# A change to a kernel

A Trainium2 kernel in raw Bass. Each change is traced through the code before it is run; then its result is given, and at the end why.

## The inputs

From the reference program:

~~~python
kernel_name = 'mk_flamingo_gated_d1_seqx_r4_1cbab5'
~~~

The reference program's inputs, by name, type and shape:

~~~text
x: float32 [2, 1024, 256]
ctx_1024: float32 [2, 64, 256]
g_xattn: float32 [1]
g_ffn: float32 [1]
L0_xattn_Wq: float32 [256, 1024]
L0_xattn_Wk: float32 [256, 1024]
L0_xattn_Wv: float32 [256, 1024]
L0_xattn_Wo: float32 [1024, 256]
L0_xattn_bo: float32 [256]
L0_ffn_gate_w: float32 [256, 8]
L0_ffn_w1: float32 [8, 256, 1024]
L0_ffn_b1: float32 [8, 1024]
L0_ffn_w2: float32 [8, 1024, 256]
L0_ffn_b2: float32 [8, 256]
~~~

## The kernel

This version passes the check below. Parts that the changes do not touch are left out, as marked.

~~~python
import concourse.bass as bass
from concourse import mybir
from contextlib import ExitStack
def gated_cross_attention_moe_kernel(nc, x, ctx_tokens, g_xattn, g_ffn, Wq, Wk, Wv, Wo, bo,
                                     gate_w, w1, b1, w2, b2, out):
    f32 = mybir.dt.float32
    f32r = mybir.dt.float32r
    u32 = mybir.dt.uint32
    i32 = mybir.dt.int32
    ALU = mybir.AluOpType
    ACT = mybir.ActivationFunctionType
    AX = mybir.AxisListType.X
    ds = bass.ds
    P = 128
    B, S, D = x.shape
    M = ctx_tokens.shape[1]
    HD = Wq.shape[1]
    DH = 64
    H = HD // DH
    E, _, F = w1.shape
    TOP = 2
    NT = B * S // P
    TB = S // P
    KD = D // P
    NP = HD // P
    NF = F // P
    HM = H * M
    CH = 512
    NCH = S // CH
    BANK = 512
    NQ = B * TOP
    SCALE = DH ** -0.5
    EPS = 1e-5
    LEAD, LAG = 2, 3
    assert 2 * DH == P and 2 * M == P and B * M == P and TOP == 2 and NCH == 2 and KD == 2
    x_rows = x.rearrange("b (p t) d -> p b t d", t=TB)
    out_rows = out.rearrange("(b p t) d -> p b t d", b=B, t=TB)
    cursor = [(nc.sbuf_base + 63) // 64 * 64]
    def place(name, shape, dtype=f32, at=None):
        size = 4
        for n in shape[1:]:
            size *= n
        offset = cursor[0] if at is None else at[0]
        t = nc.alloc_sbuf_tensor_at(name, shape, dtype, offset=offset)
        (cursor if at is None else at)[0] = offset + (size + 31) // 32 * 32
        return t
    xt = place("xt", [P, NT, D])
    ident = place("ident", [P, P])
# ... lines 49 to 76 left out
    share = place("share", [P, TOP])
    mix = place("mix", [P, TOP + 1, E])
    b1T = place("b1T", [P, E, NF])
    b2T = place("b2T", [P, E, KD])
    b1m = place("b1m", [P, TOP, NF, E])
    b2m = place("b2m", [P, KD, E])
    ones_row = place("ones_row", [1, P])
    iota = place("iota", [P, E])
    b1sel = place("b1sel", [P, B, TOP, NF])
    b2sel = place("b2sel", [P, B, KD])
    swt = place("swt", [P, NQ])
    bo_row = place("bo_row", [1, D])
    warm_w = place("warm_w", [P, P])
    warm = place("warm", [1, 2])
    cursor[0] = (cursor[0] + 63) // 64 * 64
    first = [cursor[0]]
    wq_sb = place("wq_sb", [P, KD, HD], at=first)
    wk_sb = place("wk_sb", [P, KD, HD], at=first)
    wv_sb = place("wv_sb", [P, KD, HD], at=first)
    wo_sb = place("wo_sb", [P, NP, D], at=first)
    wqT = place("wqT", [P, NP, D], at=first)
    kT_sb = place("kT_sb", [P, NP, B, M], at=first)
    vT_sb = place("vT_sb", [P, NP, B, M], at=first)
    ctx_sb = place("ctx_sb", [P, D], at=first)
    ctxT = place("ctxT", [P, KD, P], at=first)
    first2 = [cursor[0]]
    stage_w1 = [place("stage_w1_0", [P, KD, F], at=first2)]
    stage_w2 = [place("stage_w2_0", [P, NF, D], at=first2)]
    w1_hi = [place("w1_hi_0", [P, KD, F], f32r, at=first2)]
    w1_lo = [place("w1_lo_0", [P, KD, F], f32r, at=first2)]
    w2_hi = [place("w2_hi_0", [P, NF, D], f32r, at=first2)]
    w2_lo = [place("w2_lo_0", [P, NF, D], f32r, at=first2)]
    first3 = [first2[0]]
    oT = place("oT", [P, KD, S], at=first2)
# ... lines 111 to 130 left out
    w1_lo.append(place("w1_lo_1", [P, KD, F], f32r, at=second2))
    w2_hi.append(place("w2_hi_1", [P, NF, D], f32r, at=second2))
    w2_lo.append(place("w2_lo_1", [P, NF, D], f32r, at=second2))
    gel = place("gel", [P, 4, CH], at=sx_home)
    h_hi = place("h_hi", [P, 4, CH], f32r, at=second2)
    h_lo = place("h_lo", [P, 4, CH], f32r, at=third)
    assert second2[0] <= third[0] and third[0] <= second[0]
    def as_f32(ap):
        return ap.bitcast(f32)
    stack = ExitStack()
    with stack:
        ps = stack.enter_context(nc.psum_tensor("ps", [P, 8, BANK], f32))
        def sem(name):
            return stack.enter_context(nc.semaphore(name))
        ld_ctx, ld_wv, ld_wo = (sem("ld_" + n) for n in ("ctx", "wv", "wo"))
        ld_wq = [sem(f"ld_wq_{i}") for i in range(2)]
        ld_wk = [sem(f"ld_wk_{i}") for i in range(2)]
        ld_x = [sem(f"ld_x_{i}") for i in range(3)]
        ld_g, ld_bo, ld_gate, ld_b12 = sem("ld_g"), sem("ld_bo"), sem("ld_gate"), sem("ld_b12")
        ident_ready, zeros_ready, rows_ready = sem("ident_ready"), sem("zeros_ready"), sem("rows_ready")
        warm_ready, guess_ready = sem("warm_ready"), sem("guess_ready")
        tanh_done, tg_spread, tg_ready = sem("tanh_done"), sem("tg_spread"), sem("tg_ready")
        grp_done, grp_act, grp_dve = sem("grp_done"), sem("grp_act"), sem("grp_dve")
        grp_hi = sem("grp_hi")
        stats_done, ln_step, pool_step = sem("stats_done"), sem("ln_step"), sem("pool_step")
        ln_ready, xc_ready = sem("ln_ready"), sem("xc_ready")
        xn_ready, xT_done, xhi_ready, xlo_ready = (
            sem(n) for n in ("xn_ready", "xT_done", "xhi_ready", "xlo_ready"))
        scores_done, head_done, max_done, sub_done, exp_done, sum_done, recip_done, mul_done = (
            sem(n) for n in ("scores_done", "head_done", "max_done", "sub_done", "exp_done", "sum_done",
                             "recip_done", "mul_done"))
        pT_done, phi_ready, plo_ready, out_done, x1_done = (
            sem(n) for n in ("pT_done", "phi_ready", "plo_ready", "out_done", "x1_done"))
        y_ready, yT_done, yhi_ready, ylo_ready = (
            sem(n) for n in ("y_ready", "yT_done", "yhi_ready", "ylo_ready"))
        rep_ready, logits_done, idx_ready, gap_ready, gap_done, sel_ready = (
            sem(n) for n in ("rep_ready", "logits_done", "idx_ready", "gap_ready", "gap_done", "sel_ready"))
        y_rstd = sem("y_rstd")
        staged_w1 = [sem("staged_w1_0"), sem("staged_w1_1")]
        staged_half = [sem("staged_half_0"), sem("staged_half_1")]
        staged_w2 = [sem("staged_w2_0"), sem("staged_w2_1")]
        w_hi_done, w_lo_done = sem("w_hi_done"), sem("w_lo_done")
        h_done, gelu_done, hhi_ready, hlo_ready, w2_done = (
            sem(n) for n in ("h_done", "gelu_done", "hhi_ready", "hlo_ready", "w2_done"))
        FREE_BANKS, FREE_GELS, FREE_SPLITS = 2, 4, 4
        PIECES0 = 4
        Y1_AT = 4
        MEANS_AT, LOGITS_AT, SHARES_AT = Y1_AT + TB, Y1_AT + TB + 1, Y1_AT + TB + 2
        LOGITS = [2, 7]
        EARLY = {NT: (0, 1), NT + 1: (2,)}
        EARLY_BANK = [2, 3, 7]
        OWN_BANK = 5
        def behind(q, c):
            return 4 if q == 0 and c == 0 else 2
        def staged(q):
            return 16 * (q // TOP + q % TOP)
        PIECES = [0, 0, 0, 0, 2, 1, 1, 1, 1, 2, 2, 1, 2, 1, 2, 0]
        assert sum(PIECES) == len(PIECES) == NCH * NF
        def pieces(q, c, f):
            if q + 1 == NQ:
                return []
            if q > 0:
                return [(c, f)]
            n = c * NF + f
            return [(i // NF, i % NF) for i in range(sum(PIECES[:n]), sum(PIECES[:n + 1]))]
        FINISH_AT = (1, 1)
        def back_pair(c, f):
            return {(0, 1): 0, (0, 2): 1, (0, 3): 2, (0, 4): 3, (1, 3): 4, (1, 4): 5}.get((c, f))
        def sum_is_through(eng, b, c):
            eng.wait_ge(w2_done, ((b * TOP + TOP - 1) * NCH + c + 1) * NF + FREE_SPLITS)
            if b > 0:
                eng.wait_ge(oTT_done, (b - 1) * (TB // 2) + (c + 1) * (TB // 2 // NCH))
        def over_chunks(eng, q, body):
            if q in (0, NQ - 1):
                for c in range(NCH):
                    body(c)
            else:
                with eng.Fori(0, NCH) as c:
                    body(c)
        oT0_ready, oT1_ready, oTT_done, x2_done, stored = (
            sem(n) for n in ("oT0_ready", "oT1_ready", "oTT_done", "x2_done", "stored"))
        A0, V0 = [("A", i) for i in range(8)], [("vT", 0), ("vT", 1)] + [("VW", i) for i in range(4)]
        LATE = {5: ("VW", 4), 7: ("VW", 6)}
        late_groups = [(kind, i + odd) for kind, i in LATE.values() for odd in range(2)]
        setup_groups = [("ctxT", 0), ("kT", 0), ("kT", 1)] + [("wqT", i) for i in range(4)]
        groups = setup_groups + A0 + V0 + late_groups
        number = {g: n for n, g in enumerate(groups)}
        GRP_BANK = dict(zip(groups, [0, 1, 2, 3, 4, 5, 6, 0, 1, 2, 3, 4, 5, 6, 1, 2, 3, 4, 5, 0, 6] + [0, 1] * len(LATE)))
        assert all(s % 2 == 1 for s in LATE)
        GRP_BEFORE = {g: next((h for h in reversed(groups[:n]) if GRP_BANK[h] == GRP_BANK[g]), None)
                      for n, g in enumerate(groups)}
        ACT_READS = [("kT", 0), ("wqT", 0), ("wqT", 1), ("wqT", 2), ("vT", 0)]
        reader = {}
        counts = {"act": 0, "dve": 0}
        for kind, i in groups:
            who = "act" if (kind, i) in ACT_READS else "dve"
            counts[who] += 1
            reader[(kind, i)] = (who, counts[who])
        HI_AT = {g: n + 1 for n, g in enumerate(g for g in groups if g[0] in ("A", "VW"))}
        def a_part(w, i):
            half, ct, odd = i // 4, i // 2 % 2, i % 2
            return w[:, ct, :].rearrange("p (b u m x) -> p u m b x", b=B, u=4, x=M)[:, 2 * half + odd, :, :, :]
        def wait_group_read(eng, kind, i):
            who, n = reader[(kind, i)]
            eng.wait_ge(grp_act if who == "act" else grp_dve, n)
        STEPS = list(range(-LEAD, NT + LAG))
        Y_WITH_X = {8: 0, 9: 1, 10: 2, 11: 3, 12: 4, 13: 6}
        Y_AFTER = {12: 5, 13: 7}
        ROUTE0 = 14
        Y_PARTS = [(0, 4), (4, 8), (8, 12), (12, 16)]
        X_PARTS = [(0, TB // 2), (TB // 2, TB), (TB, NT)]
        def run_steps(step):
            for s in STEPS:
                step(s, s % 2)
        def active(t):
            return 0 <= t < NT
        def wait_pos(eng, s, v):
            if v > 0:
                eng.wait_ge(s, v)
        block = stack.enter_context(nc.Block())
        @block.sync
        def _(sp):
            def load_x(i, b, t0, t1):
                sp.dma_start(xt[:, b * TB + t0:b * TB + t1, :], x_rows[:, b, t0:t1, :]).then_inc(ld_x[i], 16)
            sp.dma_start(ctx_sb[:, :], ctx_tokens.rearrange("b m d -> (b m) d")).then_inc(ld_ctx, 16)
            sp.dma_start(wk_sb[:, :, 0:HD // 2], Wk.rearrange("(k p) n -> p k n", p=P)[:, :, 0:HD // 2]).then_inc(ld_wk[0], 16)
            load_x(0, 0, 0, TB // 2)
            for half in range(2):
                cols = slice(half * HD // 2, (half + 1) * HD // 2)
                sp.dma_start(wq_sb[:, :, cols], Wq.rearrange("(k p) n -> p k n", p=P)[:, :, cols]).then_inc(ld_wq[half], 16)
            sp.dma_start(wv_sb[:, :, :], Wv.rearrange("(k p) n -> p k n", p=P)).then_inc(ld_wv, 16)
            load_x(1, 0, TB // 2, TB)
            sp.dma_start(wo_sb[:, :, :], Wo.rearrange("(k p) n -> p k n", p=P)).then_inc(ld_wo, 16)
            load_x(2, 1, 0, TB)
            sp.dma_start(gate_sb[:, :, :], gate_w.rearrange("(k p) e -> p k e", p=P)).then_inc(ld_gate, 16)
            sp.dma_start(b1T[:, :, :], b1.rearrange("e (f p) -> p e f", p=P), allow_slow_non_contiguous=True).then_inc(ld_b12, 16)
            sp.dma_start(b2T[:, :, :], b2.rearrange("e (k p) -> p e k", p=P), allow_slow_non_contiguous=True).then_inc(ld_b12, 16)
            sp.wait_ge(grp_done, len(groups))
            for q in range(NQ):
                b, slot = q // TOP, q % TOP
                if q < TOP:
                    sp.wait_ge(*((x1_done, 1) if slot == 0 else (scores_done, NT)))
                else:
                    sp.wait_ge(w_lo_done, PIECES0 + 2 * NCH * NF * (q - TOP))
                sp.wait_ge(idx_ready, b + 1)
                e = sp.value_load(idx[0:1, b, slot:slot + 1], min_val=0, max_val=E - 1)
                w1_e = w1[ds(e, 1), :, :].rearrange("o (k p) n -> p (o k) n", p=P)
                if q == 0:
                    for half in range(2):
                        cols = slice(half * F // 2, (half + 1) * F // 2)
                        sp.dma_start(stage_w1[slot][:, :, cols], w1_e[:, :, cols]).then_inc(staged_half[half], 16)
                else:
                    sp.dma_start(stage_w1[slot][:, :, :], w1_e).then_inc(staged_w1[slot], 16)
                sp.dma_start(stage_w2[slot][:, :, :],
                             w2[ds(e, 1), :, :].rearrange("o (k p) n -> p (o k) n", p=P)).then_inc(staged_w2[slot], 16)
            for i in range(NT // 2):
                b, t = i * 2 // TB, i * 2 % TB
                sp.wait_ge(x2_done, i + 1)
                sp.dma_start(out_rows[:, b, t:t + 2, :], xt[:, i * 2:i * 2 + 2, :]).then_inc(stored, 16)
            sp.wait_ge(stored, 16 * (NT // 2))
        @block.gpsimd
        def _(pool):
            nc.gpsimd.memset(ident[:, :], 0.0).then_inc(zeros_ready, 1)
            pool.wait_ge(zeros_ready, 1)
            nc.gpsimd.affine_select(out=ident[:, :], in_=ident[:, :], compare_op=ALU.not_equal, fill=1.0,
                                    base=0, pattern=[[-1, P]], channel_multiplier=1).then_inc(ident_ready, 1)
            nc.gpsimd.memset(ones_row[:, :], 1.0).then_inc(rows_ready, 1)
            for e in range(E):
                last = nc.gpsimd.memset(iota[:, e:e + 1], float(e))
            last.then_inc(rows_ready, 1)
            pn = [0]
            def link(ins):
                pn[0] += 1
                ins.then_inc(pool_step, 1)
                pool.wait_ge(pool_step, pn[0])
            def newton(t0, t1, rstd, var, guess):
                r, n = rstd[:, t0:t1], t1 - t0
                v, u = ve_p[:, 0:n], nu_p[:, 0:n]
                tt, ts = nc.gpsimd.tensor_tensor, nc.gpsimd.tensor_scalar
                pool.wait_ge(guess_ready, guess)
                link(ts(v, var[:, t0:t1], -0.5, None, ALU.mult))
                for _ in range(3):
                    link(tt(u, v, r, ALU.mult))
                    link(tt(u, u, r, ALU.mult))
                    link(ts(u, u, 1.5, None, ALU.add))
                    link(tt(r, u, r, ALU.mult))
            def y_rstds(i):
                newton(*Y_PARTS[i], rstd2, ve_y, len(X_PARTS) + i + 1)
                pool.sem_inc(y_rstd, 1)
# ... lines 320 to 343 left out
            run_steps(step)
            pool.wait_ge(sel_ready, 1)
            for t in range(TB, NT):
                if t == Y_PARTS[3][0]:
# ... lines 348 to 355 left out
        def _(act):
# ... lines 357 to 360 left out
            def y_high(t, bank, c0, until):
                act.wait_ge(yT_done, until)
                for k in range(KD):
                    last = nc.scalar.activation(yT_hi[:, k, t * P:(t + 1) * P],
                                                ps[:, bank, c0 + k * P:c0 + (k + 1) * P],
                                                ACT.Copy, accum_out=ysum[:, k, t:t + 1])
                last.then_inc(yhi_ready, 1)
            def route(b):
                act.wait_ge(gap_ready, b + 1)
                nc.scalar.activation(gap[:, 1:2], gap[:, 0:1], ACT.Tanh, scale=0.5 / S).then_inc(gap_done, 1)
            def w1_high(half):
                cols = slice(half * F // 2, (half + 1) * F // 2)
                act.wait_ge(staged_half[half], 16)
                nc.scalar.activation(w1_hi[0][:, :, cols], stage_w1[0][:, :, cols], ACT.Copy).then_inc(w_hi_done, 1)
            def w2_high(half):
                rows = slice(half * NF // 2, (half + 1) * NF // 2)
                act.wait_ge(staged_w2[0], 16)
                act.wait_ge(sel_ready, 1)
                nc.scalar.activation(w2_hi[0][:, rows, :], stage_w2[0][:, rows, :], ACT.Copy,
                                     scale=swt[:, 0:1]).then_inc(w_hi_done, 1)
# ... lines 381 to 384 left out
            def group(kind, i):
                n = number[(kind, i)]
                bank = ps[:, GRP_BANK[(kind, i)], :]
                if kind in ("kT", "vT"):
                    act.wait_ge(grp_done, n + 1)
                    dst = kT_sb if kind == "kT" else vT_sb
                    nc.scalar.activation(dst[:, 4 * i:4 * i + 4, :, :].rearrange("p m b j -> p (m b j)"), bank, ACT.Copy,
                                         scale=SCALE if kind == "kT" else 1.0).then_inc(grp_act, 1)
                if kind == "wqT":
                    act.wait_ge(grp_done, n + 1)
# ... lines 395 to 405 left out
            def x_high(t):
                act.wait_ge(xT_done, t + 1)
                wait_pos(act, scores_done, t - 1)
                nc.scalar.activation(xT_hi[:, t % 2, :, :], ps[:, 7, 0:D].rearrange("p (k i) -> p k i", k=KD),
                                     ACT.Copy).then_inc(xhi_ready, 1)
# ... lines 411 to 419 left out
            def heads(t):
                par = t % 2
                act.wait_ge(max_done, t + 1)
                wait_pos(act, pT_done, 2 * (t - 1))
                for h in range(H // 2, H):
                    c0 = h * M
                    last = nc.scalar.activation(sx[:, par, c0:c0 + M], ps[:, 2 * par + 1, c0 - BANK:c0 - BANK + M],
                                                ACT.Exp, bias=mx[:, par, h:h + 1],
                                                accum_out=sm[:, par, h:h + 1])
                last.then_inc(head_done, 1)
# ... lines 430 to 471 left out
            run_steps(step)
            def finish(b, c):
                sum_is_through(act, b, c)
                nc.scalar.activation(oT[:, 0, c * CH:(c + 1) * CH], ps[:, 2 * c, :], ACT.Identity,
                                     bias=b2sel[:, b, 0:1]).then_inc(oT0_ready, 1)
            act.sem_inc(gelu_done, FREE_BANKS)
            for q in range(NQ):
# ... lines 479 to 482 left out
                if slot == TOP - 1 and b + 1 < B:
                    act.wait_ge(sel_ready, b + 2)
                def chunk(c):
                    for f in range(NF):
                        n = (c + q * NCH) * NF + f
                        act.wait_ge(h_done, n + 1)
                        act.wait_ge(hlo_ready, n + 1)
                        h_bank = EARLY_BANK[f] if q == 0 and c == 0 and f < 3 else 4 + f % 2
                        nc.scalar.activation(gel[:, f % 4, :], ps[:, h_bank, :], ACT.Gelu,
                                             bias=b1sel[:, b, slot, f:f + 1]).then_inc(gelu_done, 1)
                        if q == 0 and n == 2:
                            w2_high(1)
                        if q == 0 and n == SHARES_AT:
                            route(1)
                        for pc, pf in pieces(q, c, f):
                            nxt = 1 - slot
                            if pf == 0:
                                act.wait_ge(w2_done, q * NCH * NF + FREE_SPLITS)
                                act.wait_ge(staged_w1[nxt], staged(q + 1))
                                act.wait_ge(staged_w2[nxt], ((q + 1) // TOP + 1) * 16)
                            nc.scalar.activation(w1_hi[nxt][:, ds(pc, 1), pf * P:(pf + 1) * P],
                                                 stage_w1[nxt][:, ds(pc, 1), pf * P:(pf + 1) * P],
                                                 ACT.Copy).then_inc(w_hi_done, 1)
                            nc.scalar.activation(w2_hi[nxt][:, pf, ds(pc * P, P)], stage_w2[nxt][:, pf, ds(pc * P, P)],
                                                 ACT.Copy, scale=swt[:, q + 1:q + 2]).then_inc(w_hi_done, 1)
                        if q == 0:
                            if 0 <= n - Y1_AT < TB:
                                t = TB + n - Y1_AT
                                y_high(t, 6 + t % 2, 0, t + 1)
                        if q == NQ - 1 and (c, f) == FINISH_AT:
                            finish(B - 1, 0)
                over_chunks(act, q, chunk)
            finish(B - 1, 1)
        @block.vector
        def _(dve):
            ln = [0]
            def link(ins):
                ln[0] += 1
                ins.then_inc(ln_step, 1)
                dve.wait_ge(ln_step, ln[0])
            def norm(t0, t1, mean, rstd, var, parts=range(4)):
                tiles, n = slice(t0, t1), t1 - t0
                me, ce, mo, co = (stats1[:, tiles, i] for i in (1, 2, 4, 5))
                m, r = mean[:, tiles], rstd[:, tiles]
                v, d, u = var[:, tiles], dm[:, 0:n], nu[:, 0:n]
                tt, ts, stt = nc.vector.tensor_tensor, nc.vector.tensor_scalar, nc.vector.scalar_tensor_tensor
                if 0 in parts:
                    tt(d, me, mo, ALU.subtract)
                    tt(m, me, mo, ALU.add)
                    link(tt(v, ce, co, ALU.add))
                    ts(m, m, 0.5, None, ALU.mult)
                    tt(d, d, d, ALU.mult)
                    link(ts(v, v, 1.0 / D, EPS, ALU.mult, ALU.add))
                    link(stt(v, d, 0.25, v, ALU.mult, ALU.add))
                    link(ts(r.bitcast(i32), v.bitcast(i32), -0.5, float(0x5F3759DF), ALU.mult, ALU.add))
                for part in (1, 2, 3):
                    if part in parts:
                        link(stt(u, v, -0.5, r, ALU.mult, ALU.mult))
                        link(tt(u, u, r, ALU.mult))
                        link(stt(r, u, 1.5, r, ALU.add, ALU.mult))
            stats_at = [0]
            stats_of = {}
            def x_stats(i, tiles):
                dve.wait_ge(ld_x[i], 16)
                for t in tiles:
                    nc.vector.bn_stats(stats1[:, t, :], xt[:, t, :]).then_inc(stats_done, 1)
                    stats_at[0] += 1
                    stats_of[t] = stats_at[0]
            def x_norm(i):
                t0, t1 = X_PARTS[i]
                dve.wait_ge(stats_done, stats_of[t1 - 1])
                norm(t0, t1, mean1, rstd1, ve_x, (0,))
                dve.sem_inc(guess_ready, 1)
            def group(kind, i):
# ... lines 557 to 561 left out
                if kind == "kT":
                    dve.wait_ge(grp_done, n + 1)
                    nc.vector.tensor_scalar(kT_sb[:, 4 * i:4 * i + 4, :, :].rearrange("p m b j -> p (m b j)"), bank,
                                            SCALE, None, ALU.mult).then_inc(grp_dve, 1)
                if kind == "wqT":
                    dve.wait_ge(grp_done, n + 1)
# ... lines 568 to 584 left out
            def x_low(t):
                q = t % 2
                src = ps[:, 7, 0:D].rearrange("p (k i) -> p k i", k=KD)
                dve.wait_ge(xhi_ready, t + 1)
                nc.vector.tensor_tensor(xT_lo[:, q, :, :], src, as_f32(xT_hi[:, q, :, :]),
                                        ALU.subtract).then_inc(xlo_ready, 1)
# ... lines 591 to 606 left out
            def step(s, par):
# ... lines 608 to 624 left out
                if active(t):
                    q = (par - 1) % 2
                    dve.wait_ge(exp_done, t + 1)
                    nc.vector.tensor_reduce(sm[:, q, 0:H // 2], sx[:, q, 0:BANK].rearrange("p (h m) -> p h m", m=M),
                                            AX, ALU.add).then_inc(sum_done, 1)
                    dve.wait_ge(sum_done, t + 1)
                    dve.wait_ge(head_done, t + 1)
# ... lines 632 to 647 left out
                if active(t):
                    dve.wait_ge(scores_done, t + 1)
                    sc = ps[:, 2 * par:2 * par + 2, :].rearrange("p a (h m) -> p (a h) m", m=M)
                    nc.vector.tensor_reduce(mx[:, par, :], sc, AX, ALU.max, negate=True).then_inc(max_done, 1)
                if s in Y_AFTER:
                    y_low(Y_AFTER[s], 7, D, Y_AFTER[s] + 1)
                t = s
                if active(t):
                    dve.wait_ge(max_done, t + 1)
                    wait_pos(dve, pT_done, 2 * (t - 1))
                    nc.vector.tensor_tensor(sx[:, par, 0:BANK].rearrange("p (h m) -> p h m", m=M),
                                            sc[:, 0:H // 2, :],
                                            mx[:, par, 0:H // 2].unsqueeze(2).broadcast_to([P, H // 2, M]),
                                            ALU.add).then_inc(sub_done, 1)
                if s == 0:
                    group("vT", 1)
# ... lines 664 to 687 left out
            def residual(t):
                tile = xt[:, ds(t, 1), :].rearrange("p o d -> p (o d)")
                q = t % 2
                dve.wait_ge(out_done, t + 1)
                nc.vector.tensor_tensor(tile, ps[:, 6, q * D:(q + 1) * D], tile, ALU.add).then_inc(x1_done, 1)
            def residual_stats(t):
                dve.wait_ge(x1_done, t + 1)
                nc.vector.bn_stats(stats2[:, t, :], xt[:, t, :]).then_inc(stats_done, 1)
                stats_at[0] += 1
                stats_of[("x1", t)] = stats_at[0]
            def y_guess(i):
                t0, t1 = Y_PARTS[i]
                dve.wait_ge(stats_done, stats_of[("x1", t1 - 1)])
                norm(t0, t1, mean2, rstd2, ve_y, (0,))
                dve.sem_inc(guess_ready, 1)
            def y_tile(t):
                dve.wait_ge(y_rstd, t // 4 + 1)
                wait_pos(dve, yT_done, t - 1)
                nc.vector.tensor_scalar(yb[:, t % 2, :], xt[:, t, :], mean2[:, t:t + 1], rstd2[:, t:t + 1],
                                        ALU.subtract, ALU.mult).then_inc(y_ready, 1)
            def y_low(t, bank, c0, until):
                dve.wait_ge(yhi_ready, until)
                nc.vector.tensor_tensor(yT_lo[:, :, t * P:(t + 1) * P],
                                        ps[:, bank, c0:c0 + D].rearrange("p (k i) -> p k i", k=KD),
                                        as_f32(yT_hi[:, :, t * P:(t + 1) * P]), ALU.subtract).then_inc(ylo_ready, 1)
            def route_means(b):
                link(nc.vector.tensor_reduce(rep[:, :], ysum[:, :, b * TB:(b + 1) * TB], AX, ALU.add))
                nc.vector.tensor_copy(repb[:, :, :], rep[:, :].unsqueeze(2).broadcast_to([P, KD, P])).then_inc(rep_ready, 1)
            def route_pick(b):
                dve.wait_ge(logits_done, b + 1)
                link(nc.vector.tensor_copy(lg[:, :], ps[:, LOGITS[b], D:D + E]))
                link(nc.vector.max(top[:, :], lg[:, :]))
                nc.vector.max_index(idx[:, b, :], top[:, :], lg[:, :]).then_inc(idx_ready, 1)
                nc.vector.tensor_tensor(gap[:, 0:1], top[:, 0:1], top[:, 1:2], ALU.subtract).then_inc(gap_ready, 1)
                dve.wait_ge(idx_ready, b + 1)
                link(nc.vector.tensor_copy(idxf[:, :], idx[:, b, 0:TOP]))
                nc.vector.tensor_tensor(hot[:, :, :], iota[:, :].unsqueeze(1).broadcast_to([P, TOP, E]),
                                        idxf[:, :].unsqueeze(2).broadcast_to([P, TOP, E]), ALU.is_equal)
# ... lines 726 to 743 left out
            def w1_low(half):
                cols = slice(half * F // 2, (half + 1) * F // 2)
                dve.wait_ge(w_hi_done, half + 1)
                nc.vector.tensor_tensor(w1_lo[0][:, :, cols], stage_w1[0][:, :, cols],
                                        as_f32(w1_hi[0][:, :, cols]), ALU.subtract).then_inc(w_lo_done, 1)
            def w2_low(half):
                rows = slice(half * NF // 2, (half + 1) * NF // 2)
                dve.wait_ge(w_hi_done, 2 + half + 1)
                nc.vector.scalar_tensor_tensor(w2_lo[0][:, rows, :], stage_w2[0][:, rows, :], swt[:, 0:1],
                                               as_f32(w2_hi[0][:, rows, :]), ALU.mult,
                                               ALU.subtract).then_inc(w_lo_done, 1)
            run_steps(step)
            def along_expert_0(n):
                if n == 2:
                    w2_low(1)
                if n == 3:
                    y_guess(3)
                if 0 <= n - Y1_AT < TB:
                    t = TB + n - Y1_AT
                    y_low(t, 6 + t % 2, 0, t + 1)
                if n == MEANS_AT:
                    route_means(1)
                if n == LOGITS_AT:
                    route_pick(1)
                if n == SHARES_AT:
                    route_shares(1)
            def second_residual(pair):
                tiles = xt[:, 2 * pair:2 * pair + 2, :]
                dve.wait_ge(oTT_done, pair + 1)
                nc.vector.tensor_tensor(tiles, ps[:, 6 + pair % 2, :].rearrange("p (t d) -> p t d", t=2), tiles,
                                        ALU.add).then_inc(x2_done, 1)
            def finish(b, c):
                sum_is_through(dve, b, c)
                nc.vector.tensor_scalar(oT[:, 1, c * CH:(c + 1) * CH], ps[:, 2 * c + 1, :], b2sel[:, b, 1:2],
                                        None, ALU.add).then_inc(oT1_ready, 1)
            for q in range(NQ):
                b, slot = q // TOP, q % TOP
                if slot == 0 and b > 0:
                    for c in range(NCH):
                        finish(b - 1, c)
                def chunk(c):
                    for f in range(NF):
                        n = (c + q * NCH) * NF + f
                        dve.wait_ge(gelu_done, n + 1 + FREE_BANKS)
                        dve.wait_ge(w2_done, n + 1)
                        nc.vector.tensor_copy(h_hi[:, f % 4, :], gel[:, f % 4, :]).then_inc(hhi_ready, 1)
                        dve.wait_ge(hhi_ready, n + 1)
                        nc.vector.tensor_tensor(h_lo[:, f % 4, :], gel[:, f % 4, :], as_f32(h_hi[:, f % 4, :]),
                                                ALU.subtract).then_inc(hlo_ready, 1)
                        for pc, pf in pieces(q, c, f):
                            nxt, i = 1 - slot, (pc + q * NCH) * NF + pf
                            dve.wait_ge(w_hi_done, PIECES0 + i * 2 + 1)
                            nc.vector.tensor_tensor(w1_lo[nxt][:, ds(pc, 1), pf * P:(pf + 1) * P],
                                                    stage_w1[nxt][:, ds(pc, 1), pf * P:(pf + 1) * P],
                                                    as_f32(w1_hi[nxt][:, ds(pc, 1), pf * P:(pf + 1) * P]),
                                                    ALU.subtract).then_inc(w_lo_done, 1)
                            dve.wait_ge(w_hi_done, PIECES0 + i * 2 + 2)
                            nc.vector.scalar_tensor_tensor(w2_lo[nxt][:, pf, ds(pc * P, P)],
                                                           stage_w2[nxt][:, pf, ds(pc * P, P)], swt[:, q + 1:q + 2],
                                                           as_f32(w2_hi[nxt][:, pf, ds(pc * P, P)]), ALU.mult,
                                                           ALU.subtract).then_inc(w_lo_done, 1)
                        if q == 0:
                            along_expert_0(n)
                        if q == NQ - 1:
                            if (c, f) == FINISH_AT:
                                finish(B - 1, 0)
                            if back_pair(c, f) is not None:
                                second_residual(back_pair(c, f))
                over_chunks(dve, q, chunk)
            finish(B - 1, 1)
            for pair in range(NT // 2 - 2, NT // 2):
                second_residual(pair)
        @block.tensor
        def _(pe):
            mm = nc.tensor.matmul
            pe.wait_ge(warm_ready, 1)
            def warm_up(n):
                for _ in range(n):
                    mm(ps[:, 7, 0:P], warm_w[:, :], warm_w[:, :], start=True, stop=True)
            def three(acc, hi_w, lo_w, hi_x, lo_x, start, stop):
                mm(acc, hi_w, hi_x, start=start, stop=False)
                mm(acc, hi_w, lo_x, start=False, stop=False)
                return mm(acc, lo_w, hi_x, start=False, stop=stop)
            def group(kind, i):
                n = number[(kind, i)]
# ... lines 829 to 831 left out
                if kind == "ctxT":
                    pe.wait_ge(ident_ready, 1)
                    pe.wait_ge(ld_ctx, 16)
                    for k in range(KD):
                        last = nc.tensor.transpose(bank[:, k * P:(k + 1) * P], ctx_sb[:, k * P:(k + 1) * P], ident[:, :])
                if kind in ("kT", "vT"):
                    w_sb = wk_sb if kind == "kT" else wv_sb
                    pe.wait_ge(ld_wk[i] if kind == "kT" else ld_wv, 16)
                    wait_group_read(pe, "ctxT", 0)
                    for m in range(4):
# ... lines 842 to 853 left out
            def two_banks(kind, i):
                banks = []
                for odd in range(2):
                    banks.append(ps[:, GRP_BANK[(kind, i + odd)], :])
                    if GRP_BEFORE[(kind, i + odd)]:
                        wait_group_read(pe, *GRP_BEFORE[(kind, i + odd)])
                return banks
# ... lines 861 to 898 left out
            pe.wait_ge(tanh_done, 1)
            mm(ps[:, 7, 0:2], ones_row[:, :], tg_row[:, :], start=True, stop=True).then_inc(tg_spread, 1)
            for i in range(4):
                group("wqT", i)
# ... lines 903 to 990 left out
            def y_transpose(t, bank, c0):
                pe.wait_ge(y_ready, t + 1)
                for k in range(KD):
                    last = nc.tensor.transpose(ps[:, bank, c0 + k * P:c0 + (k + 1) * P],
                                               yb[:, t % 2, k * P:(k + 1) * P], ident[:, :])
                last.then_inc(yT_done, 1)
            def route(b):
                pe.wait_ge(rep_ready, b + 1)
                pe.wait_ge(ylo_ready, (b + 1) * TB)
                pe.wait_ge(ld_gate, 16)
                for k in range(KD):
                    last = mm(ps[:, LOGITS[b], D:D + E], repb[:, k, :], gate_sb[:, k, :], start=(k == 0), stop=(k == KD - 1))
                last.then_inc(logits_done, 1)
            def first_layer(q, c, f):
                slot, n = q % TOP, (c + q * NCH) * NF + f
                tok = (c + q // TOP * NCH) * CH
                first = q == 0 and c == 0
                h_bank = EARLY_BANK[f] if first and f < 3 else 4 + f % 2
                if not (first and f < OWN_BANK):
                    pe.wait_ge(gelu_done, n + 1)
                for k in range(KD):
                    hi, lo = (w[slot][:, k, f * P:(f + 1) * P] for w in (w1_hi, w1_lo))
                    last = three(ps[:, h_bank, :], hi, lo, yT_hi[:, k, ds(tok, CH)], yT_lo[:, k, ds(tok, CH)],
                                 k == 0, k == KD - 1)
                last.then_inc(h_done, 1)
            run_steps(step)
            pe.wait_ge(plo_ready, 2 * NT)
            pe.sem_inc(w2_done, FREE_SPLITS)
            def second_layer(q, c, f):
                slot, n = q % TOP, (c + q * NCH) * NF + f
                if f == 0 and q >= TOP:
                    pe.wait_ge(oT0_ready, q // TOP * NCH)
                    pe.wait_ge(oT1_ready, q // TOP * NCH)
                pe.wait_ge(hlo_ready, n + 1 + FREE_GELS)
                for d in range(KD):
                    hi, lo = (w[slot][:, f, d * P:(d + 1) * P] for w in (w2_hi, w2_lo))
                    acc = ps[:, ds(c * KD + d, 1), :].rearrange("p o n -> p (o n)")
                    last = three(acc, hi, lo, h_hi[:, f % 4, :], h_lo[:, f % 4, :],
                                 slot == 0 and f == 0, slot == TOP - 1 and f == NF - 1)
                last.then_inc(w2_done, 1)
            def back(pair):
                c = pair // (CH // P // 2)
                pe.wait_ge(oT0_ready, c + 1)
                pe.wait_ge(oT1_ready, c + 1)
                if pair >= 2:
                    pe.wait_ge(x2_done, pair - 1)
                for j in range(2 * KD):
                    t0 = (2 * pair + j // KD) * P % S
                    last = nc.tensor.transpose(ps[:, 6 + pair % 2, j * P:(j + 1) * P],
                                               oT[:, j % KD, t0:t0 + P], ident[:, :])
                last.then_inc(oTT_done, 1)
            def along_expert_0(n):
                if 0 <= n - Y1_AT < TB:
                    t = TB + n - Y1_AT
                    if t == TB:
                        pe.wait_ge(x1_done, NT)
                    if t == TB + 1:
                        pe.wait_ge(gelu_done, FREE_BANKS + 3)
                    pe.wait_ge(ylo_ready, max(TB, t - 1))
                    y_transpose(t, 6 + t % 2, 0)
                if n == LOGITS_AT:
                    route(1)
            for q in range(NQ):
                b, slot = q // TOP, q % TOP
                def chunk(c):
                    if q > 0:
                        pe.wait_ge(w_lo_done, q * (2 * NCH * NF) + PIECES0)
                    for f in range(NF):
                        lag = behind(q, c)
                        if q == 0 and c == 0:
                            if f < 3:
                                continue
                            if f == NF // 2:
                                pe.wait_ge(w_lo_done, 2)
                        first_layer(q, c, f)
                        if q == 0:
                            along_expert_0(c * NF + f)
                        if q == NQ - 1 and back_pair(c, f) is not None:
                            back(back_pair(c, f))
                        if q == 0 and c == 0 and f == lag:
                            pe.wait_ge(w_lo_done, 3)
                        if f >= lag:
                            second_layer(q, c, f - lag)
                    for f in range(NF - behind(q, c), NF):
                        if q == 0 and c == 0 and f == NF // 2:
                            pe.wait_ge(w_lo_done, PIECES0)
                        second_layer(q, c, f)
                over_chunks(pe, q, chunk)
            for pair in range(NT // 2 - 2, NT // 2):
                back(pair)
_INS = ["x", "ctx_1024", "g_xattn", "g_ffn", "L0_xattn_Wq", "L0_xattn_Wk", "L0_xattn_Wv", "L0_xattn_Wo",
        "L0_xattn_bo", "L0_ffn_gate_w", "L0_ffn_w1", "L0_ffn_b1", "L0_ffn_w2", "L0_ffn_b2"]
def kernel(**inputs):
    import numpy as _np
    import concourse.bacc as _bacc
    from concourse import mybir as _mybir
    from concourse.bass_utils import run_bass_kernel_spmd as _run
    nc = _bacc.Bacc("TRN2", target_bir_lowering=False, num_devices=1)
    arrays, args = {}, []
    for name in _INS:
        a = _np.ascontiguousarray(inputs[name])
        arrays[f"in_{name}_dram"] = a
        args.append(nc.dram_tensor(f"in_{name}_dram", a.shape, _mybir.dt.from_np(a.dtype), kind="ExternalInput").ap())
    shape = inputs["x"].shape
    out = nc.dram_tensor("out_0_dram", (shape[0] * shape[1], shape[2]), _mybir.dt.float32,
                         kind="ExternalOutput").ap()
    gated_cross_attention_moe_kernel(nc, *args, out)
    r = _run(nc, [arrays], core_ids=[0])
    return r.results[0]["out_0_dram"].reshape(shape)
~~~

## The check

Each version is built for the chip and then run in the instruction-level simulator with its race detector on. The run must end, and the outputs must be finite and agree with the reference within bounds. A version can fail by a data race, a semaphore race, a deadlock, NaN or inf, wrong values, a read of memory that it has not written, or a refusal by the build. The simulator fills memory that was never written with NaN and refuses most reads of bytes that still belong to an earlier tile.

## Change 1, to the kernel above

~~~diff
--- before.py
+++ after.py
@@ -88,6 +88,8 @@
     bo_row = place("bo_row", [1, D])
     warm_w = place("warm_w", [P, P])
     warm = place("warm", [1, 2])
+    b2_rows = place("b2_rows", [E, D])
+    mixT = place("mixT", [E, P])
     cursor[0] = (cursor[0] + 63) // 64 * 64
     first = [cursor[0]]
     wq_sb = place("wq_sb", [P, KD, HD], at=first)
@@ -147,6 +149,9 @@
         ld_wk = [sem(f"ld_wk_{i}") for i in range(2)]
         ld_x = [sem(f"ld_x_{i}") for i in range(3)]
         ld_g, ld_bo, ld_gate, ld_b12 = sem("ld_g"), sem("ld_bo"), sem("ld_gate"), sem("ld_b12")
+        ld_b2 = sem("ld_b2")
+        mixT_done, mixT_ready, b2_done, b2_added = (sem(n) for n in ("mixT_done", "mixT_ready", "b2_done", "b2_added"))
+        tile_done, tile_ready = sem("tile_done"), sem("tile_ready")
         ident_ready, zeros_ready, rows_ready = sem("ident_ready"), sem("zeros_ready"), sem("rows_ready")
         warm_ready, guess_ready = sem("warm_ready"), sem("guess_ready")
         tanh_done, tg_spread, tg_ready = sem("tanh_done"), sem("tg_spread"), sem("tg_ready")
@@ -193,15 +198,23 @@
                 return [(c, f)]
             n = c * NF + f
             return [(i // NF, i % NF) for i in range(sum(PIECES[:n]), sum(PIECES[:n + 1]))]
+        T_END = NT - CH // P
+        TILE_BANK = [2, 3, 6, 7]
+        B2_MIX_AT, B2_ROW_AT, B2_BANK = 5, 6, 7
+        def by_tokens(q, c):
+            return q >= TOP and c == NCH - 1
         FINISH_AT = (1, 1)
-        def back_pair(c, f):
-            return {(0, 1): 0, (0, 2): 1, (0, 3): 2, (0, 4): 3, (1, 3): 4, (1, 4): 5}.get((c, f))
+        def back_pair(q, c, f):
+            return {(TOP, 0, 1): 0, (TOP, 0, 2): 1, (TOP, 0, 3): 2, (TOP, 0, 4): 3,
+                    (NQ - 1, 1, 3): 4, (NQ - 1, 1, 4): 5}.get((q, c, f))
+        def back_bank(pair):
+            return 6 + pair % 2 if pair < TB // 2 else pair - TB // 2
         def sum_is_through(eng, b, c):
             eng.wait_ge(w2_done, ((b * TOP + TOP - 1) * NCH + c + 1) * NF + FREE_SPLITS)
             if b > 0:
                 eng.wait_ge(oTT_done, (b - 1) * (TB // 2) + (c + 1) * (TB // 2 // NCH))
         def over_chunks(eng, q, body):
-            if q in (0, NQ - 1):
+            if q != 1:
                 for c in range(NCH):
                     body(c)
             else:
@@ -265,6 +278,7 @@
             sp.dma_start(gate_sb[:, :, :], gate_w.rearrange("(k p) e -> p k e", p=P)).then_inc(ld_gate, 16)
             sp.dma_start(b1T[:, :, :], b1.rearrange("e (f p) -> p e f", p=P), allow_slow_non_contiguous=True).then_inc(ld_b12, 16)
             sp.dma_start(b2T[:, :, :], b2.rearrange("e (k p) -> p e k", p=P), allow_slow_non_contiguous=True).then_inc(ld_b12, 16)
+            sp.dma_start(b2_rows[:, :], b2[:, :]).then_inc(ld_b2, 16)
             sp.wait_ge(grp_done, len(groups))
             for q in range(NQ):
                 b, slot = q // TOP, q % TOP
@@ -283,11 +297,14 @@
                     sp.dma_start(stage_w1[slot][:, :, :], w1_e).then_inc(staged_w1[slot], 16)
                 sp.dma_start(stage_w2[slot][:, :, :],
                              w2[ds(e, 1), :, :].rearrange("o (k p) n -> p (o k) n", p=P)).then_inc(staged_w2[slot], 16)
-            for i in range(NT // 2):
+            for i in range(T_END // 2):
                 b, t = i * 2 // TB, i * 2 % TB
                 sp.wait_ge(x2_done, i + 1)
                 sp.dma_start(out_rows[:, b, t:t + 2, :], xt[:, i * 2:i * 2 + 2, :]).then_inc(stored, 16)
-            sp.wait_ge(stored, 16 * (NT // 2))
+            for t in range(T_END, NT):
+                sp.wait_ge(tile_ready, t - T_END + 1)
+                sp.dma_start(out_rows[:, B - 1, t - TB:t - TB + 1, :], xt[:, t:t + 1, :]).then_inc(stored, 16)
+            sp.wait_ge(stored, 16 * (T_END // 2 + NT - T_END))
         @block.gpsimd
         def _(pool):
             nc.gpsimd.memset(ident[:, :], 0.0).then_inc(zeros_ready, 1)
@@ -512,7 +529,6 @@
                         if q == NQ - 1 and (c, f) == FINISH_AT:
                             finish(B - 1, 0)
                 over_chunks(act, q, chunk)
-            finish(B - 1, 1)
         @block.vector
         def _(dve):
             ln = [0]
@@ -770,8 +786,17 @@
             def second_residual(pair):
                 tiles = xt[:, 2 * pair:2 * pair + 2, :]
                 dve.wait_ge(oTT_done, pair + 1)
-                nc.vector.tensor_tensor(tiles, ps[:, 6 + pair % 2, :].rearrange("p (t d) -> p t d", t=2), tiles,
+                nc.vector.tensor_tensor(tiles, ps[:, back_bank(pair), :].rearrange("p (t d) -> p t d", t=2), tiles,
                                         ALU.add).then_inc(x2_done, 1)
+            def b2_row(n):
+                if n == B2_MIX_AT:
+                    dve.wait_ge(mixT_done, 1)
+                    nc.vector.tensor_copy(mixT[:, :], ps[0:E, B2_BANK, 0:P]).then_inc(mixT_ready, 1)
+                if n == B2_ROW_AT:
+                    dve.wait_ge(b2_done, 1)
+                    tiles = xt[:, T_END:NT, :]
+                    row = ps[:, B2_BANK, D:2 * D].unsqueeze(1).broadcast_to([P, NT - T_END, D])
+                    nc.vector.tensor_tensor(tiles, row, tiles, ALU.add).then_inc(b2_added, 1)
             def finish(b, c):
                 sum_is_through(dve, b, c)
                 nc.vector.tensor_scalar(oT[:, 1, c * CH:(c + 1) * CH], ps[:, 2 * c + 1, :], b2sel[:, b, 1:2],
@@ -804,15 +829,19 @@
                                                            ALU.subtract).then_inc(w_lo_done, 1)
                         if q == 0:
                             along_expert_0(n)
-                        if q == NQ - 1:
-                            if (c, f) == FINISH_AT:
-                                finish(B - 1, 0)
-                            if back_pair(c, f) is not None:
-                                second_residual(back_pair(c, f))
+                        if q == TOP and c == 0:
+                            b2_row(f)
+                        if q == NQ - 1 and (c, f) == FINISH_AT:
+                            finish(B - 1, 0)
+                        if q >= TOP and back_pair(q, c, f) is not None:
+                            second_residual(back_pair(q, c, f))
                 over_chunks(dve, q, chunk)
-            finish(B - 1, 1)
-            for pair in range(NT // 2 - 2, NT // 2):
-                second_residual(pair)
+            dve.wait_ge(b2_added, 1)
+            for t in range(T_END, NT):
+                j = t - T_END
+                dve.wait_ge(tile_done, j + 1)
+                nc.vector.tensor_tensor(xt[:, t, :], ps[:, TILE_BANK[j], 0:D], xt[:, t, :],
+                                        ALU.add).then_inc(tile_ready, 1)
         @block.tensor
         def _(pe):
             mm = nc.tensor.matmul
@@ -1016,12 +1045,44 @@
             run_steps(step)
             pe.wait_ge(plo_ready, 2 * NT)
             pe.sem_inc(w2_done, FREE_SPLITS)
+            def token_tile(q, f, j):
+                slot, acc = q % TOP, ps[:, TILE_BANK[j], 0:D]
+                toks = slice(j * P, (j + 1) * P)
+                return three(acc, h_hi[:, f % 4, toks], h_lo[:, f % 4, toks], w2_hi[slot][:, f, :], w2_lo[slot][:, f, :],
+                             slot == 0 and f == 0, slot == TOP - 1 and f == NF - 1)
+            def last_tiles():
+                half = CH // P // 2
+                n = (NCH * NQ - 1) * NF
+                pe.wait_ge(hlo_ready, n + NF - 1 + FREE_GELS)
+                for j in range(half):
+                    token_tile(NQ - 1, NF - 2, j)
+                pe.wait_ge(hlo_ready, n + NF + FREE_GELS)
+                for j in range(2 * half):
+                    if j >= half:
+                        token_tile(NQ - 1, NF - 2, j)
+                    token_tile(NQ - 1, NF - 1, j).then_inc(tile_done, 1)
+            def b2_row(n):
+                if n == B2_MIX_AT:
+                    pe.wait_ge(sel_ready, B)
+                    nc.tensor.transpose(ps[0:E, B2_BANK, 0:P], mix[:, TOP, :], ident[:, :]).then_inc(mixT_done, 1)
+                if n == B2_ROW_AT:
+                    pe.wait_ge(ld_b2, 16)
+                    pe.wait_ge(mixT_ready, 1)
+                    mm(ps[:, B2_BANK, D:2 * D], mixT[:, :], b2_rows[:, :], start=True, stop=True).then_inc(b2_done, 1)
             def second_layer(q, c, f):
                 slot, n = q % TOP, (c + q * NCH) * NF + f
                 if f == 0 and q >= TOP:
                     pe.wait_ge(oT0_ready, q // TOP * NCH)
                     pe.wait_ge(oT1_ready, q // TOP * NCH)
                 pe.wait_ge(hlo_ready, n + 1 + FREE_GELS)
+                if by_tokens(q, c):
+                    if f == 0:
+                        pe.wait_ge(x2_done, TB // 2)
+                        pe.wait_ge(b2_added, 1)
+                    for j in range(CH // P):
+                        last = token_tile(q, f, j)
+                    last.then_inc(w2_done, 1)
+                    return
                 for d in range(KD):
                     hi, lo = (w[slot][:, f, d * P:(d + 1) * P] for w in (w2_hi, w2_lo))
                     acc = ps[:, ds(c * KD + d, 1), :].rearrange("p o n -> p (o n)")
@@ -1036,7 +1097,7 @@
                     pe.wait_ge(x2_done, pair - 1)
                 for j in range(2 * KD):
                     t0 = (2 * pair + j // KD) * P % S
-                    last = nc.tensor.transpose(ps[:, 6 + pair % 2, j * P:(j + 1) * P],
+                    last = nc.tensor.transpose(ps[:, back_bank(pair), j * P:(j + 1) * P],
                                                oT[:, j % KD, t0:t0 + P], ident[:, :])
                 last.then_inc(oTT_done, 1)
             def along_expert_0(n):
@@ -1065,8 +1126,10 @@
                         first_layer(q, c, f)
                         if q == 0:
                             along_expert_0(c * NF + f)
-                        if q == NQ - 1 and back_pair(c, f) is not None:
-                            back(back_pair(c, f))
+                        if q == TOP and c == 0:
+                            b2_row(f)
+                        if q >= TOP and back_pair(q, c, f) is not None:
+                            back(back_pair(q, c, f))
                         if q == 0 and c == 0 and f == lag:
                             pe.wait_ge(w_lo_done, 3)
                         if f >= lag:
@@ -1074,10 +1137,10 @@
                     for f in range(NF - behind(q, c), NF):
                         if q == 0 and c == 0 and f == NF // 2:
                             pe.wait_ge(w_lo_done, PIECES0)
-                        second_layer(q, c, f)
+                        if q < NQ - 1 or c < NCH - 1:
+                            second_layer(q, c, f)
                 over_chunks(pe, q, chunk)
-            for pair in range(NT // 2 - 2, NT // 2):
-                back(pair)
+            last_tiles()
 _INS = ["x", "ctx_1024", "g_xattn", "g_ffn", "L0_xattn_Wq", "L0_xattn_Wk", "L0_xattn_Wv", "L0_xattn_Wo",
         "L0_xattn_bo", "L0_ffn_gate_w", "L0_ffn_w1", "L0_ffn_b1", "L0_ffn_w2", "L0_ffn_b2"]
 def kernel(**inputs):
~~~

### Trace

1. Hunks in order.
 - SBUF: `b2_rows` [E, D] and `mixT` [E, P] are placed before `first`.
 - Semaphores: `ld_b2`, `mixT_done`, `mixT_ready`, `b2_done`, `b2_added`, `tile_done`, `tile_ready`.
 - Helpers: `T_END`, `TILE_BANK = [2, 3, 6, 7]`, `B2_BANK = 7`, `by_tokens`, `back_pair` with q, `back_bank`; `over_chunks` loops dynamically only for q == 1.
 - sync: load of `b2_rows`; stores of six pairs, then four single tiles.
 - scalar: the last `finish(B - 1, 1)` is removed.
 - vector: `second_residual` uses `back_bank`; `b2_row` added; the tail adds tiles from `TILE_BANK`.
 - tensor: `token_tile`, `last_tiles`, `b2_row`; `second_layer` gains a token-major branch; `back` moves to q = 2 for pairs 0 to 3.

2. Sizes. `2 * M == P` and `B * M == P` give B = 2, M = 64. `KD == 2` gives D = 256, `NCH == 2` gives S = 1024, TB = 8, NT = 16. `sum(PIECES[:]) == NCH * NF` with 16 entries gives NF = 8. NQ = 4 and T_END = 12. The SBUF growth is 1024 + 512 bytes per partition, which is small; the total cannot be formed.

3. Does `token_tile` compute the right thing? `h_hi[:, f % 4, toks]` is [128 hidden, 128 tokens] stationary and `w2_hi[slot][:, f, :]` is [128, 256] moving. The result is [tokens, D] in `ps[:, TILE_BANK[j], 0:D]`, the sum over f of h times scaled w2, with the three hi/lo products. `start` falls only on slot 0, f = 0, its first matmul, and each tile has its own bank. One bank holds 512 fp32, and 256 are used. Operands and values are sound.

4. Do the last counts end? For q = 3, c = 1, `second_layer` runs for f = 0..5 inside the loop, and the trailing two are skipped, so `w2_done` stops at 62 + 4 = 66. The largest vector wait is `dve.wait_ge(w2_done, n + 1)` with n = 63, that is 64. `last_tiles` has n = 56 and waits hlo 56 + 7 + 4 = 67, then 68, which match f = 6 and f = 7. `tile_done` reaches 4, each increment on that tile's last matmul. `stored` is 16 * (6 + 4), matching ten DMAs. No hang here.

5. Does the early `back` have its inputs and banks? Pairs 0..3 at q = 2, c = 0, f = 1..4 wait `oT0_ready` and `oT1_ready` at 1 or 2; the vector half is `finish(0, c)` before q = 2. The scalar half for b = 0 is in omitted lines. Pairs 4 and 5 at q = 3, c = 1, f = 3, 4 wait oT ready 3, which `finish(B - 1, 0)` supplies at (1, 1) after `w2_done` 60. They use banks 0 and 1, which those finishes have read by then. Pair 2 waits `x2_done` 1 before reusing bank 6, and pair 3 waits `x2_done` 2 before reusing bank 7. These close.

6. Are banks 2, 3, 6, 7 free at the token branch? At q = 2, c = 1, f = 0 the tensor queue waits oT ready 2, so banks 2 and 3 have been read, and then `pe.wait_ge(x2_done, TB // 2)`, 4, and `pe.wait_ge(b2_added, 1)`. All readers of banks 6 and 7 are covered there.

7. Is bank 7 free when `b2_row` first writes it? Tensor order at q = 2, c = 0, where lag = 2:
 - f = 4: `first_layer`, `b2_row(4)` (nothing), `back(3)`, which writes the whole of bank 7 (`back_bank(3)` = 6 + 1) and increments `oTT_done` to 4, then `second_layer(2)`.
 - f = 5: `first_layer(5)`, then `b2_row(5)`: `pe.wait_ge(sel_ready, B)` and `nc.tensor.transpose(ps[0:E, B2_BANK, 0:P], mix[:, TOP, :], ident[:, :])`, into columns 0..127 of bank 7.
 Vector order: at f = 4, after `h_lo` of f = 4 and its pieces, `second_residual(3)` waits `oTT_done` 4 and reads `ps[:, 7, :]`, all 512 columns, incrementing `x2_done` to 4.

8. Which tensor wait between `back(3)` and the transpose implies that read has finished?
 - `second_layer(2)`: n = 34, waits `hlo_ready` 34 + 1 + 4 = 39. With the four free splits (the scalar wait `n + 1` at n = 0 needs such a head start, and the final wait of 68 for 64 splits fixes it at 4), this says `h_lo` of f = 2 is done.
 - `first_layer(5)`: n = 37, waits `gelu_done` 38. `act.sem_inc(gelu_done, FREE_BANKS)` gives 2, so 36 gelus are done, the last being n = 35, f = 3. That gelu waited `hlo_ready` 36, a split of n = 31. The scalar pieces wait on `w2_done` and staging semaphores only.
 - `sel_ready` 2 is met from route 1, back in q = 0; the scalar queue waits it as `b + 2` before q = 1 ends.
 - `x2_done`: the last tensor wait is 2, in `back(3)`.
 The vector engine's newest event known to the tensor queue is therefore the split of f = 2, while `second_residual(3)` stands behind the split of f = 4. Nothing orders them.

9. Can some other path close it? Vector's `second_residual(3)` waits on the tensor engine, never the reverse. `mixT_ready`, waited on at f = 6, comes from a vector copy placed at f = 5, after the residual in vector order, but it only orders the second write (`mm` into columns D..2D). The transpose itself precedes it. The first wait that demands `x2_done` 4 is in the token branch, later. So a tensor write to bank 7, partitions 0..E-1, columns 0..127 is unordered with a vector read of the same bytes. The Trainium skill's PSUM page says two engines on one bank and quadrant at once collide, with no arbitration. A late vector read would also take transposed mix values into tile 6 of `xt`.

10. Remaining places. `mixT` is written by `tensor_copy` from PSUM partitions 0..E-1, then read by the matmul after `mixT_ready`; `b2_rows` is awaited by `ld_b2`. The broadcast add reads one PSUM and one SBUF tensor, which VectorE may do. `b2_done` and `b2_added` are single increments. The final vector adds wait `b2_added` before rewriting `xt`. The writer of `mix[:, TOP, :]` is in the omitted part of `route_shares` and is not judged.

11. Forecast: the matrix work is sound and the counts end, but the transpose in `b2_row(5)` reuses bank 7 with only `sel_ready` awaited, while `second_residual(3)` may still be reading it. The missing ordering holds on every schedule, so the race detector should report it before any value is compared. Wrong values are possible only if the timing slips, and rank below.

Verdict before the run: it fails with a data race (chance of passing: 6 in 100).

### Result

The version failed with a data race.

~~~text
PsumBankConflict: PSUM bank conflict (core 0): DVE READ(ps) and the earlier PE WRITE(ps) both use PSUM bank 7, partitions 0-31, and nothing orders them: the earlier instruction is PE instruction #1353 and engine DVE is only synchronized with PE instructions through #1340.
Prior Instruction I-4481 :  PE Matmult wait:S[sel_ready]>=2 out=[dt.float32@ps_set+3584:[[4096, 8], [1, 128]]] in=[dt.float32@ident_50_set:[[128, 128], [1, 128]], dt.float32@mix_79_set+16:[[24, 128], [1, 8]]] start_tensor_calc=True stop_tensor_calc=True is_transpose=True tile_size=(128, 32) tile_position=(0, 0)  update:S[mixT_done]++1
Current Instruction I-2590 : DVE TensorTensor wait:S[oTT_done]>=4 out=[dt.float32@xt_49_set+1536:[[4096, 128], [1, 512]]] in=[dt.float32@ps_set+3584:[[4096, 128], [1, 512]], dt.float32@xt_49_set+1536:[[4096, 128], [1, 512]]] op=AluOpType.add  update:S[x2_done]++1
~~~

## Trying a fix

Steps 7 to 9 found it. PE #1353, waiting only for `sel_ready`, is the transpose in `b2_row(5)`; DVE's read, waiting for `oTT_done` 4, is `second_residual(3)`. DVE's horizon, #1340, is the end of `back(3)`; twelve matmuls lie between. PE needs `x2_done` 4 before the transpose.

~~~diff
--- before.py
+++ after.py
@@ -1065,4 +1065,5 @@
                 if n == B2_MIX_AT:
                     pe.wait_ge(sel_ready, B)
+                    pe.wait_ge(x2_done, TB // 2)
                     nc.tensor.transpose(ps[0:E, B2_BANK, 0:P], mix[:, TOP, :], ident[:, :]).then_inc(mixT_done, 1)
                 if n == B2_ROW_AT:
~~~

The fourth `x2_done` increment comes from `second_residual(3)`, so bank 7 has been read before the transpose. That residual needs `back(3)` and work up to f = 4, all issued before the new wait, so no cycle forms. The later matmul, row read and token tiles keep their waits, and no count or space changes. The remaining risk is a second fault in the tail or in the left-out writer of `mix[:, TOP, :]`. Chance of passing: 90 in 100.

The patched version passed the check.

The run confirms that the wait for `x2_done` 4 orders `second_residual(3)` before the transpose, that no cycle forms and that nothing else fails the check; the patched version was not run on a chip. It cures the fault. It gives up the overlap of that residual with the transpose and the tensor work queued behind it. That #1340 ends `back(3)` is counted from printed lines, not printed in the message.

## Why change 1 failed

The Trainium skill's PSUM page decides it: two engines may not use one bank and quadrant at once, and nothing arbitrates. Before the change, the only tensor writes to banks 6 and 7 in this late stretch were those of `back`, each from pair 2 on behind `pe.wait_ge(x2_done, pair - 1)`. The new transpose borrowed bank 7 without such a wait.

A run on a chip can go wrong: overlap raises `PSUM_COLLISION`, and a late read adds mix values into tile 6.

The trace in hindsight. The forecast before the run was right. Steps 7 and 8 decided it. Step 8 misnames the newest known vector event: the `x2_done` wait for 2 in `back(3)` implies `second_residual(1)`, which follows the split of f = 2 in vector order. That is still before the split of f = 3, so the finding holds.

Step 9 is false in "never the reverse": the token branch has `pe.wait_ge(x2_done, TB // 2)`, and `mixT_ready` at f = 6 also implies the residual, as the step itself goes on to say. Both come after the transpose, so the finding stands.

Step 8 infers the head start of `hlo_ready`, whose increment is in left-out lines. Step 5 leaves the scalar `finish` for b = 0 unseen, and step 10 the writer of `mix`; the patched version's pass shows no fault in either.

To carry over. When a change borrows a PSUM bank for a new tensor write, check that the tensor queue has already waited on the semaphore of that bank's last reader, with that reader's count, or on an event that is ordered after that read; an old, long-satisfied semaphore orders nothing that came after it was met.
